# A change to a kernel

A Trainium2 kernel in raw Bass. Each change is traced through the code before it is run; then its result is given, and at the end why.

## The inputs

From the reference program:

~~~python
kernel_name = 'mk_perceiver_d2_seqx_r4_526a19'
~~~

The reference program's inputs, by name, type and shape:

~~~text
x: float32 [16, 64, 256]
ctx_1024: float32 [16, 256, 256]
fside_BxSxS2_0: float32 [16, 64, 256]
mask_BxSxS2_ik1: int32 [16, 64, 256]
L0_xattn_wq_k: float32 [256, 256]
L0_xattn_wq_b: float32 [256]
L0_xattn_wk_k: float32 [256, 256]
L0_xattn_wk_b: float32 [256]
L0_xattn_wv_k: float32 [256, 256]
L0_xattn_wv_b: float32 [256]
L0_xattn_wo_k: float32 [256, 256]
L0_xattn_wo_b: float32 [256]
L0_attn_Wq: float32 [256, 256]
L0_attn_bq: float32 [256]
L0_attn_Wk: float32 [256, 256]
L0_attn_bk: float32 [256]
L0_attn_Wv: float32 [256, 256]
L0_attn_bv: float32 [256]
L0_attn_Wr: float32 [256, 512]
L0_attn_br: float32 [512]
L0_attn_Wo: float32 [256, 256]
L0_attn_bo: float32 [256]
L0_ffn_gate_w: float32 [8, 256]
L0_ffn_gate_b: float32 [8]
L0_ffn_expert_w: float32 [8, 256, 256]
L0_ffn_expert_b: float32 [8, 256]
L1_xattn_W_q: float32 [256, 256]
L1_xattn_b_q: float32 [256]
L1_xattn_W_k: float32 [256, 256]
L1_xattn_b_k: float32 [256]
L1_xattn_W_v: float32 [256, 256]
L1_xattn_b_v: float32 [256]
L1_xattn_W_o: float32 [256, 256]
L1_xattn_b_o: float32 [256]
L1_attn_a_params: float32 [128]
L1_attn_B_w: float32 [256, 256]
L1_attn_C_w: float32 [256, 256]
L1_attn_D: float32 [256]
L1_ffn_norm1_w: float32 [256]
L1_ffn_Wq: float32 [256, 256]
L1_ffn_Wk: float32 [256, 64]
L1_ffn_Wv: float32 [256, 64]
L1_ffn_Wo: float32 [256, 256]
L1_ffn_norm2_w: float32 [256]
L1_ffn_router_w: float32 [256, 8]
L1_ffn_router_b: float32 [8]
L1_ffn_W1: float32 [8, 256, 1024]
L1_ffn_b1: float32 [8, 1024]
L1_ffn_W2: float32 [8, 256, 1024]
L1_ffn_b2: float32 [8, 1024]
L1_ffn_W3: float32 [8, 1024, 256]
L1_ffn_b3: float32 [8, 256]
~~~

## The kernel

This version passes the check below. Parts that the changes do not touch are left out, as marked.

~~~python
from contextlib import ExitStack
import numpy as np
import concourse.bass as bass
from concourse import mybir
F32 = mybir.dt.float32
F16 = mybir.dt.float16
I32 = mybir.dt.int32
U32 = mybir.dt.uint32
ALU = mybir.AluOpType
ACT = mybir.ActivationFunctionType
AX = mybir.AxisListType
P = 128
SEQS, SEQ, D = 16, 64, 256
KEYS = 256
TOKENS = SEQS * SEQ
TILES = TOKENS // P
DC = D // P
HEADS, DH = 16, 16
PAIRS = HEADS // 2
ROT = 32
EXPERTS = 8
FF = 1024
# ... lines 23 to 25 left out
PIECE = 512
PIECES = DC * 2 * FF // PIECE + FT * D // PIECE
# ... lines 28 to 41 stand in the diff
    "ffn": {"gate_w": 16, "gate_b": 8, "we": 4096, "be": 16},
    "xa1": {"wq": 512, "wk": 512, "wv": 512, "wo": 512, "bq": 2, "bk": 2, "bv": D, "bo": D},
# ... lines 44 to 50 stand in the diff
    def __init__(self, sem, base):
        self.sem, self.base = sem, base
def hold(eng, signal, n):
    if isinstance(n, int) and n <= 0:
        return
    eng.wait_ge(signal.sem, n + (signal.base + CREDIT))
# ... lines 57 to 71 left out
        self.eng, self.sem, self.n = eng, sem, 0
    def link(self, ins):
        ins.then_inc(self.sem, 1)
        self.n += 1
        self.eng.wait_ge(self.sem, self.n)
    def mark(self, ins):
        ins.then_inc(self.sem, 1)
        self.n += 1
    def join(self):
        self.eng.wait_ge(self.sem, self.n)
    def restart(self):
        if self.n:
            self.join()
            self.eng.sem_clear(self.sem)
            self.n = 0
def build(nc, t):
    ctx = ExitStack()
    with ctx:
        def sb(name, cols, dt=F32):
            return ctx.enter_context(nc.sbuf_tensor(name, [P, cols], dt))
        def sem(name):
            return ctx.enter_context(nc.semaphore(name))
        W = {}
        arena = sb("arena", RING * PIECES * PIECE)
        taken = 0
        for pack, fields in PACKS.items():
# ... lines 98 to 110 left out
        ident = W["const"]["ident"]
# ... lines 112 to 115 left out
        xn = sb("xn", D)
# ... lines 117 to 121 left out
        half = sb("half", 3)
        junk = sb("junk", D)
        probs = sb("probs", 2 * PAIRS * KEYS)
        pt = sb("pt", 2 * PAIRS * 2 * P)
        ctx_t = sb("ctx_t", 2 * DC * KEYS)
# ... lines 127 to 130 left out
        kbuf = sb("kbuf", 4 * 1024, F16)
        vbuf = sb("vbuf", 4 * 512, F16)
        qbuf = sb("qbuf", 4 * 2048, F16)
# ... lines 134 to 139 left out
        k32, q32 = kbuf[:, :].bitcast(F32), qbuf[:, :].bitcast(F32)[:, 0:512]
        v32, pt32 = vbuf[:, :].bitcast(F32), pt
        spare = qbuf[:, :].bitcast(F32)
# ... lines 143 to 156 left out
        xs = sb("xs", 2 * DC * P)
# ... lines 158 to 166 left out
        blocks, keys, turns = q32, k32[:, 0:256], k32[:, 512:1024]
# ... lines 168 to 172 left out
        hot = sb("hot", TILES * EXPERTS)
        hot2 = sb("hot2", TILES * EXPERTS)
# ... lines 175 to 177 left out
        ones = sb("ones", P)
        half_ident = sb("half_ident", P, F16)
        two = sb("two", 1)
        wb = sb("wb", DC * D)
        cg = sb("cg", DC * D)
# ... lines 183 to 190 left out
        rot2 = sb("rot2", 2 * D)
        vsum = rot
        comb = sb("comb", TILES * EXPERTS)
        combT = gateT
        wgt = sb("wgt", TILES * 4)
        ring = [arena[:, i * PIECES * PIECE:(i + 1) * PIECES * PIECE].bitcast(F16).rearrange("p (j n) -> p j n", j=PIECES)
                for i in range(RING)]
# ... lines 198 to 216 stand in the diff
        AB = ps[:, 2048:3072]
# ... lines 218 to 224 stand in the diff
            out = {}
# ... lines 226 to 242 left out
        G = {
            "ln": signals(rows_turned),
            "xa0": signals({**cross_counts, "weighted": 2 * SEQS, **each(8 * SEQS, "masked powered"), "negated": SEQS}),
            "sa": signals({**inner_counts, **each(TILES, "r_projected r_taken biased")}),
            "ffn": signals({**rows_turned, **each(TILES, "projected resid"), "expert": 16 * CHUNKS,
                            "relued": 16 * CHUNKS, "added": 14 * CHUNKS}),
# ... lines 249 to 269 left out
        routed, placed, ranked, scattered = sem("routed"), sem("placed"), sem("ranked"), sem("scattered")
        weights_in = [sem(f"weights_in{s}") for s in range(RING)]
        weights_ready, biases_in = sem("weights_ready"), sem("biases_in")
        rows_in = [sem(f"rows_in{s}") for s in range(AHEAD)]
        rows_turned_, x_taken, hidden_done, silued, gated_done = (
# ... lines 275 to 290 stand in the diff
        def value_slot(st, i):
            return tile(v32, i % 4) if st == "la" else v32[:, (i % 2) * 512:(i % 2) * 512 + D]
# ... lines 293 to 296 left out
        XA1_PIECES = 2 * INNER_STEPS + 2 * (TILES + 1)
# ... lines 298 to 304 stand in the diff
                sp.sem_inc(counter, CREDIT)
# ... lines 306 to 308 left out
            for name in ("const", "xa0"):
                sp.dma_start(W[name]["whole"], t[name]).then_inc(loaded[name][0], 16)
            def load_context(st, b):
                hold(sp, G[st]["c_split"], b - 1)
                sp.sem_inc(sp_passed, 1)
                src = t["ctx"][bass.ds(b, 1), :, :].rearrange("b p n -> (b p) n")
                sp.dma_start(contexts[b % 2], src).then_inc(ctx_loaded[b % 2], 16)
            def load_gp_turned(b):
                hold(sp, G["xa0"]["pt_dve"], 2 * b - 2)
                sp.sem_inc(sp_passed, 1)
                src = t["gp_turned"][bass.ds(b, 1), :, :].rearrange("b p n -> (b p) n")
# ... lines 320 to 345 left out
            for name in ("xa1", "la", "moe"):
                sp.dma_start(W[name]["whole"], t[name]).then_inc(loaded[name][0], 16)
# ... lines 348 to 359 left out
            for b in range(2):
# ... lines 361 to 367 stand in the diff
                pass_piece(c)
            for k in range(XA1_STEPS):
                if k == 0:
                    load_context("xa1", 2)
                if k + 3 < SEQS:
# ... lines 373 to 378 stand in the diff
                sp.dma_start(ring[e % RING], w_parts[e * PIECES:(e + 1) * PIECES, :, :].rearrange("j p n -> p j n"))\
                  .then_inc(weights_in[e % RING], 16)
            for s in range(2):
                sp.wait_ge(piece_stored[s], 16 * EXPERTS * PIECES // 2)
# ... lines 383 to 393 stand in the diff
                hold(sp, G["blocks"]["summed"], before)
                sp.sem_inc(sp_passed, 1)
# ... lines 396 to 405 stand in the diff
            def turn_rows(g, h):
# ... lines 407 to 426 left out
                last.then_inc(g["projected"].sem, 1)
# ... lines 428 to 555 left out
                    last.then_inc(g["projected"].sem, 1)
# ... lines 557 to 685 left out
                    last.then_inc(g["projected"].sem, 1)
# ... lines 687 to 791 left out
                    last.then_inc(g["projected"].sem, 1)
# ... lines 793 to 833 left out
                    last.then_inc(g["summed"].sem, 1)
# ... lines 835 to 845 left out
                    last.then_inc(g["projected"].sem, 1)
# ... lines 847 to 863 left out
                        turn_rope(k - 4)
# ... lines 865 to 889 stand in the diff
                if b >= 1:
                    pe.wait_ge(x_taken, b)
# ... lines 892 to 897 stand in the diff
                at = pe.value_load(place_of[0:1, b:b + 1], min_val=0, max_val=(RING - 1) * 2 * PIECES * PIECE)
                return e, weight_cols[:, bass.ds(at, 2 * PIECES * PIECE)]
            def hidden(b, e, weights):
                pe.wait_ge(chosen_, b + 1)
                if b >= 1:
                    pe.wait_ge(silued, 2 * b)
# ... lines 904 to 910 stand in the diff
                for j in range(4):
                    bank = S[:, j * 512:(j + 1) * 512]
                    for k in range(DC):
                        hi, lo = (block_x[:, b % 2, (2 * part + k) * P:(2 * part + k + 1) * P] for part in range(2))
                        o = (k * 4 + j) * 2 * PIECE
                        w_hi, w_lo = weights[:, o:o + PIECE], weights[:, o + PIECE:o + 2 * PIECE]
# ... lines 917 to 919 left out
                    if j % 2 == 1:
                        last.then_inc(hidden_done, 1)
            def turn_hidden(b):
                for hf in range(2):
                    pe.wait_ge(gated_done, 2 * b + hf + 1)
# ... lines 925 to 955 stand in the diff
                    down(b - 2, held[b - 2][1])
        @block.scalar
        def _(act):
# ... lines 959 to 963 left out
            def copy_turned(g, h):
                hold(act, g["turned"], h + 1)
                act.activation(XT[:, :, bass.ts(h, P)], C[:, 0:256].rearrange("p (c n) -> p c n", c=DC), ACT.Copy)\
                   .then_inc(g["xt"].sem, 1)
# ... lines 968 to 1040 left out
            def inner(st, scale):
# ... lines 1042 to 1059 left out
                def copy_rows(i):
                    hold(act, g["turned"], i + 1)
# ... lines 1062 to 1068 stand in the diff
                    hold(act, g["rstd"], i)
# ... lines 1070 to 1140 left out
            if "la" in RUN:
                inner("la", LA_SCALE)
            act.wait_ge(routed, 1)
            act.activation(wgt[:, 8:16], wgt[:, 0:8], ACT.Exp).then_inc(prep_act, 1)
            def load_rows(b):
                act.dma_start(block_rows[:, b % AHEAD, :], x_rows[b * BLOCK:(b + 1) * BLOCK, :])\
                   .then_inc(rows_in[b % AHEAD], 16)
            def take_rows(b):
# ... lines 1149 to 1171 stand in the diff
                    for hf in range(2):
                        if b >= 1:
# ... lines 1174 to 1179 stand in the diff
                        if b >= 3:
                            hold(act, G["blocks"]["summed"], b - 2)
                        r = slice(hf * 512, (hf + 1) * 512)
                        act.activation(hid[:, (b - 1) % 2, 0, r], AB[:, r], ACT.Copy).then_inc(hid_hi, 1)
# ... lines 1184 to 1186 left out
        def _(pool):
            chain = Chain(pool, pool_chain)
            for i, value in enumerate((-0.5, LN_EPS, RMS_EPS)):
                pool.memset(half[:, i:i + 1], value).then_inc(made, 1)
            pool.memset(ones[:, :], 1.0).then_inc(made, 1)
            pool.wait_ge(made, 4)
# ... lines 1193 to 1198 stand in the diff
                pool.tensor_tensor(out, temp, half[:, 0:1], ALU.pow).then_inc(g[signal].sem, 1)
# ... lines 1200 to 1242 left out
                    pool.tensor_tensor(lo, contexts[b % 2], hi, ALU.subtract).then_inc(g["c_split"].sem, 1)
# ... lines 1244 to 1294 left out
            def inner(st):
                g, w, prev = G[st], W[st], G[PREV[st]]
                pool.wait_ge(*loaded[st])
                for k in range(INNER_STEPS):
# ... lines 1299 to 1301 left out
                    if live(k, 3, TILES):
                        if st == "sa":
                            root_of_variance(g, k - 3)
                        else:
                            inverse_root(g, k - 3, 2, mv[:, 0:1], "squared", "rstd", rstd2[:, (k - 3) % 2:(k - 3) % 2 + 1])
                            pool.tensor_tensor(tile(x, k - 3), tile(x, k - 3), tile(xn_all, k - 3), ALU.add)\
                                .then_inc(g["summed_up"].sem, 1)
# ... lines 1309 to 1315 stand in the diff
                    else:
# ... lines 1317 to 1323 left out
            if "sa" in RUN:
                inner("sa")
                pool.wait_ge(*loaded["xa1"])
# ... lines 1327 to 1416 left out
            pool.wait_ge(cleared, 16)
            pool.wait_ge(routed, 3)
# ... lines 1419 to 1432 stand in the diff
            K = W["const"]
# ... lines 1434 to 1442 left out
            def add_output(g, h, src):
# ... lines 1444 to 1446 left out
                dve.tensor_tensor(tile(x, h), src, tile(x, h), ALU.add).then_inc(g["resid"].sem, 1)
# ... lines 1448 to 1641 left out
                        chain.mark(dve.tensor_scalar(part, both[b][:, :, 0, :], K["par_x"][:, 0:1], None, ALU.mult))
# ... lines 1643 to 1694 left out
            def by_tile(v):
                return v.rearrange("p (t e) -> p t e", e=8)
            def tiles_of(row):
                return row.unsqueeze(1).broadcast_to([P, TILES, 8])
# ... lines 1699 to 1718 left out
                    chain.mark(dve.tensor_tensor(by_tile(dst[:, :]), tiles_of(K["iota"][:, 0:8]),
                                                 by_tile(topf[:, :])[:, :, rank:rank + 1].broadcast_to([P, TILES, 8]),
                                                 ALU.is_equal))
# ... lines 1722 to 1743 left out
                    dve.tensor_tensor(total, total, relu[:, a % 4, :], ALU.add).then_inc(g["added"].sem, 1)
# ... lines 1745 to 1770 left out
            if "ssm" in RUN:
# ... lines 1772 to 1789 left out
                for k in range(TILES + 3):
                    if live(k, 3, TILES):
                        i = k - 3
                        hold(dve, g["rstd"], i + 1)
                        dve.tensor_scalar(tile(xn_all, i), tile(x, i), mv_pair[:, 2 * (i % 4):2 * (i % 4) + 1],
                                          rstd_pair[:, i % 4:i % 4 + 1], ALU.subtract, ALU.mult).then_inc(g["normed"].sem, 1)
# ... lines 1796 to 1806 left out
                    if live(k, 2, TILES):
                        i = k - 2
                        add_output(g, i, S[:, 1024 + (i % 2) * 512:1024 + (i % 2) * 512 + D])
# ... lines 1810 to 1815 stand in the diff
            dve.wait_ge(*loaded["moe"])
            dve.wait_ge(prep_mm, 6)
            chain.link(dve.tensor_tensor(by_tile(logit[:, :]), by_tile(S[:, 768:832]), tiles_of(w["router_b"]), ALU.add))
# ... lines 1819 to 1827 left out
            tops, found = by_tile(top[:, :]), by_tile(topf[:, :])
            for rank, dst in ((0, hot), (1, hot2)):
# ... lines 1830 to 1849 stand in the diff
            chain.link(dve.tensor_scalar(owners, owners, float(EXPERTS - 1), None, ALU.min))
# ... lines 1851 to 1853 left out
            chain.link(dve.tensor_scalar(sixth, owners, float(2 * RING), -RING * slot_cols, ALU.is_ge, ALU.mult))
# ... lines 1855 to 1904 stand in the diff
                        dve.wait_ge(silued, 2 * b + hf + 1)
# ... lines 1906 to 1914 stand in the diff
                        if b >= 3:
# ... lines 1916 to 1939 stand in the diff
    p = np.arange(P)
    c = {"ident": np.eye(P)}
    par = (p[:, None] // DH) % 2 == np.arange(2)[None, :]
    c["par_x"] = par
# ... lines 1944 to 1950 stand in the diff
    c["halves"] = (p % 32)[:, None] // EXPERTS == np.arange(2)[None, :]
# ... lines 1952 to 1954 left out
    half = D // 2
# ... lines 1956 to 1973 left out
def pack(name, parts):
    fields = PACKS[name]
    return np.ascontiguousarray(np.concatenate(
        [np.asarray(parts[f]).reshape(P, fields[f]).astype(np.float32, copy=False) for f in fields], axis=1))
def lay_out(v):
# ... lines 1979 to 1996 left out
    by_tile = lambda r: r.reshape(-1, 2, 4, 2, ROT).transpose(0, 1, 3, 2, 4).reshape(-1, 4 * P)
# ... lines 1998 to 2010 left out
    wk = f["Wk"].reshape(D, 4, DH)[:, groups].reshape(D, D)
# ... lines 2012 to 2024 stand in the diff
        .reshape(EXPERTS * PIECES, P, PIECE)
    return {n: np.ascontiguousarray(a) for n, a in out.items()}
def program(nc, arrays):
# ... lines 2028 to 2037 stand in the diff
    from concourse.bass_utils import run_bass_kernel_spmd as run
    nc = bacc.Bacc("TRN2", target_bir_lowering=False, num_devices=1)
# ... lines 2040 to 2044 stand in the diff
~~~

## The check

Each version is built for the chip and then run in the instruction-level simulator with its race detector on. The run must end, and the outputs must be finite and agree with the reference within bounds. A version can fail by a data race, a semaphore race, a deadlock, NaN or inf, wrong values, a read of memory that it has not written, or a refusal by the build. The simulator fills memory that was never written with NaN and refuses most reads of bytes that still belong to an earlier tile.

## Change 1, to the kernel above

~~~diff
--- before.py
+++ after.py
@@ -28,14 +28,16 @@
 BLOCK = 128
 BLOCKS = (2 * TOKENS + EXPERTS * (BLOCK - 1)) // BLOCK
 RING = 3
-AHEAD = 8
+AHEAD = 7
+FAST = 3
+ROW = 2 * D + 8
 LN_EPS, RMS_EPS = 1e-5, 1e-6
 CREDIT = 1
 BIG = 3.0e38
 INNER_STEPS = TILES + 4
 SA_SCALE, LA_SCALE = (DH + ROT) ** -0.5, DH ** -0.5
 PACKS = {
-    "const": {"ident": P, "par_x": 2, "par_s": 2, "par_o": 32, "iota": 24, "causal": SEQ, "tri": P, "cos": P, "sin": P,
+    "const": {"ident": P, "par_x": 2, "par_s": 2, "par_o": 32, "iota": P, "ids": TILES, "junk": 1, "causal": SEQ, "tri": P, "cos": P, "sin": P,
               "before": P, "steps": 8, "lane": 1, "halves": 2},
     "xa0": {"wq": 512, "wk": 512, "wv": 512, "wo": 512, "bq": 2, "bk": 2, "bv": D, "bo": D},
     "sa": {"wq": 512, "wk": 512, "wr": 1024, "wv": 512, "wo": 512, "bq": 4, "bk": 2, "br": 4, "bv": D, "bo": D},
@@ -44,7 +46,7 @@
     "ssm": {"bw": 512, "ct": 512, "a": 1, "d": DC},
     "four": {"fwd": 512, "inv": 512, "sines": P},
     "la": {"wq": 512, "wk": 512, "wv": 512, "wo": 512, "norm1": D, "norm2": D},
-    "moe": {"router_w": 16, "router_b": 8, "b3": D},
+    "moe": {"router_w": 16, "router_b": 8},
 }
 STAGED = ("xa0", "sa", "ffn", "xa1", "ssm", "four", "la")
 class Signal:
@@ -198,19 +200,28 @@
         weight_cols = arena[:, :].bitcast(F16)
         piece_in = sb("piece_in", 2 * PIECE)
         piece_out = sb("piece_out", 4 * PIECE, F16)
-        row_parts = [probs[:, o:o + 1024].bitcast(F16) for o in (1024, 3072)]
+        half_before, half_ones = sb("half_before", P, F16), sb("half_ones", P, F16)
+        row_regions = [probs[:, 1024:1804], probs[:, 3072:3852], pt[:, 3072:3852]]
+        def row_part(i):
+            at = i // 3 * (ROW // 2)
+            return row_regions[i % 3][:, at:at + ROW // 2].bitcast(F16)
         slots, owner = neg[:, 64:64 + 2 * TILES].bitcast(U32), neg[:, 0:24].bitcast(I32)
         place_of, ends_of = neg[:, 24:48].bitcast(I32), neg[:, 48:56].bitcast(I32)
-        block_rows = qbuf[:, 4096:4096 + AHEAD * 2 * D].rearrange("p (s n) -> p s n", s=AHEAD)
+        block_rows = qbuf[:, 4096:4096 + AHEAD * ROW].rearrange("p (s n) -> p s n", s=AHEAD)
+        row_tags = spare[:, 2048:2048 + AHEAD * ROW // 2].rearrange("p (s n) -> p s n", s=AHEAD)[:, :, D:D + 4]
         block_x = qbuf[:, 2048:2048 + 2 * 512].rearrange("p (s n) -> p s n", s=2)
         gated = ctx_t
-        hidden_rows = probs[:, 0:2 * FF].rearrange("p (s n) -> p s n", s=2)
+        hidden_rows = [probs[:, o:o + FF] for o in (0, 2048)]
+        one_hot = [b[:, :].bitcast(F16).rearrange("p (t n) -> p t n", n=BLOCK) for b in (xs, rot2, wb)]
         hid = pt[:, :].bitcast(F16)[:, 0:4 * FF].rearrange("p (s a n) -> p s a n", s=2, a=2)
-        choice = vbuf[:, 1024:1024 + 2 * BLOCK].rearrange("p (s n) -> p s n", s=2)
-        bias_rows, bias_rest, biases = qbuf[:, 0:512], probs[:, 2048:2560], probs[:, 2560:3072]
+        choice = vbuf[:, 1024:1024 + 4 * BLOCK].rearrange("p (s n) -> p s n", s=4)
+        bias_rows, bias_rest, biases = cg[:, :].bitcast(F16)[:, 0:768], probs[:, 2048:2816], ctx_t[:, 0:768]
         block_out = vbuf[:, :].bitcast(F32)[:, 0:2 * D].rearrange("p (s n) -> p s n", s=2)
-        fetched = pt[:, :].rearrange("p (s n) -> p s n", n=D)
         route = kbuf[:, :].bitcast(F32)[:, 64:704]
+        tags = k32[:, 736:768].rearrange("p (t n) -> p t n", n=4)
+        row_weight, is_first, is_empty = k32[:, 768:772], k32[:, 772:773], k32[:, 773:774]
+        row_of = k32[:, 776:780].bitcast(U32)
+        near = [k32[:, 784 + i * 8:792 + i * 8] for i in range(5)]
         owners = route[:, 96:120]
         ps = ctx.enter_context(nc.psum_tensor("ps", [P, 8 * 512], F32))
         S = ps[:, 0:2048]
@@ -218,7 +229,7 @@
         M = ps[:, 3072:3584]
         C = ps[:, 3584:4096]
         sums = [ps[:, o:o + D] for o in (3072, 3584)]
-        turned_rows = M[:, 0:256].bitcast(F16)
+        turned_rows, gathered = M[:, 0:256].bitcast(F16), M
         block_sums = C[:, 0:D]
         shared = {}
         def signals(counts):
@@ -275,16 +286,14 @@
             sem(n) for n in ("block_turned", "block_x", "block_hidden", "block_silu", "block_gated"))
         biases_split, chosen_, h_turned, hid_hi, hid_lo, out_taken = (
             sem(n) for n in ("biases_split", "block_chosen", "block_h_turned", "block_hid_hi", "block_hid_lo", "block_taken"))
-        out_stored = [sem(f"out_stored{s}") for s in range(2)]
-        fetch_done = [sem(f"fetch_done{s}") for s in range(TILES)]
-        finished, cleared = sem("finished"), sem("cleared")
+        x_stored, prepared, added, hot_ready = (sem(n) for n in ("x_stored", "row_prepared", "rows_added", "hot_ready"))
+        cleared = sem("cleared")
         dve_chain, pool_chain = sem("dve_chain"), sem("pool_chain")
         dve_passed, pool_passed, act_passed, sp_passed = (sem(e + "_passed") for e in ("dve", "pool", "act", "sp"))
         made = sem("made")
         prep_mm, prep_dve, prep_act = sem("prep_mm"), sem("prep_dve"), sem("prep_act")
         tables, logits_taken = sem("tables"), sem("logits_taken")
         turn_tables, d_spread = sem("turn_tables"), sem("d_spread")
-        stored = sem("stored")
         block = ctx.enter_context(nc.Block())
         def tile(ap, h):
             return ap[:, bass.ts(h, D)]
@@ -298,7 +307,7 @@
         XA1_STEPS = SEQS + 1
         LA_PIECES = XA1_PIECES + 2 * XA1_STEPS
         LA_EXTRA = EXPERTS * PIECES - LA_PIECES - INNER_STEPS
-        w_parts, x_rows, y_rows = t["w_parts"], t["x_rows"], t["y_rows"]
+        w_parts, x_rows = t["w_parts"], t["x_rows"]
         @block.sync
         def _(sp):
             for counter, _ in shared.values():
@@ -361,7 +370,7 @@
                 load_context("xa1", b)
             sp.wait_ge(made, 6)
             sp.dma_start(x_rows.rearrange("(b p) n -> p b n", p=BLOCK),
-                         piece_out[:, 0:2 * D].unsqueeze(1).broadcast_to([BLOCK, BLOCKS, 2 * D])).then_inc(cleared, 16)
+                         piece_out[:, 0:ROW].unsqueeze(1).broadcast_to([BLOCK, BLOCKS, ROW])).then_inc(cleared, 16)
             load_piece(0)
             load_piece(1)
             for c in range(XA1_PIECES):
@@ -373,6 +382,8 @@
                     load_context("xa1", k + 3)
                 pass_piece(XA1_PIECES + 2 * k)
                 pass_piece(XA1_PIECES + 2 * k + 1)
+            hold(sp, G["xa1"]["c_split"], SEQS)
+            sp.dma_start(biases, t["b12"]).then_inc(biases_in, 16)
             for c in range(LA_PIECES, EXPERTS * PIECES):
                 pass_piece(c)
             def load_expert(e):
@@ -383,11 +394,17 @@
             load_expert(0)
             load_expert(1)
             hold(sp, G["la"]["xt"], TILES)
-            sp.dma_start(biases, t["b12"]).then_inc(biases_in, 16)
             load_expert(2)
+            hold(sp, G["la"]["summed_up"], TILES)
+            sp.dma_start(t["out"][0:TOKENS, :].rearrange("(i p) n -> p i n", p=P),
+                         x[:, :].rearrange("p (i n) -> p i n", n=D)).then_inc(x_stored, 16)
+            sp.dma_start(t["out"][TOKENS:TOKENS + P, :], x[:, 0:D]).then_inc(x_stored, 16)
             for e in range(RING):
                 sp.wait_ge(weights_in[e], 16)
                 sp.sem_inc(weights_ready, 1)
+            sp.wait_ge(scattered, 16 * 2 * TILES)
+            for b in range(AHEAD):
+                sp.dma_start(block_rows[:, b, :], x_rows[b * BLOCK:(b + 1) * BLOCK, :]).then_inc(rows_in[b], 16)
             sp.wait_ge(routed, 2)
             for e in range(RING, EXPERTS):
                 before = sp.value_load(ends_of[0:1, e - RING:e - RING + 1], min_val=0, max_val=BLOCKS)
@@ -396,10 +413,7 @@
                 load_expert(e)
                 sp.wait_ge(weights_in[e % RING], 16 * (e // RING + 1))
                 sp.sem_inc(weights_ready, 1)
-            for i in range(TILES):
-                sp.wait_ge(finished, i + 1)
-                sp.dma_start(t["out"][:, i * D:(i + 1) * D], x[:, i * D:(i + 1) * D]).then_inc(stored, 16)
-            sp.wait_ge(stored, 16 * TILES)
+            sp.wait_ge(added, 16 * BLOCKS)
         @block.tensor
         def _(pe):
             pe.wait_ge(*loaded["const"])
@@ -865,25 +879,15 @@
             if "la" in RUN:
                 inner("la")
             w = W["moe"]
+            pe.wait_ge(made, 8)
             pe.wait_ge(prep_dve, 6)
-            chosen = route[:, 0:64]
-            pe.matmul(S[:, 512:576], W["const"]["before"], chosen, start=True, stop=False)
+            chosen = kbuf[:, 128:192]
+            pe.matmul(S[:, 512:576], half_before[:, :], chosen, start=True, stop=False)
             for i in range(TILES - 1):
                 later = chosen[:, i * 8:(i + 1) * 8].unsqueeze(1).broadcast_to([P, TILES - 1 - i, 8])
-                pe.matmul(S[:, 512 + (i + 1) * 8:576].rearrange("p (t e) -> p t e", e=8), ones[:, :], later,
+                pe.matmul(S[:, 512 + (i + 1) * 8:576].rearrange("p (t e) -> p t e", e=8), half_ones[:, :], later,
                           start=False, stop=i == TILES - 2)
-            pe.matmul(S[:, 1024:1032], ones[:, :], route[:, 64:72], start=True, stop=True).then_inc(ranked, 1)
-            pe.wait_ge(prep_dve, 7)
-            for i in range(TILES):
-                last = pe.transpose(AB[0:8, i * P:(i + 1) * P], comb[:, i * 8:(i + 1) * 8], ident)
-            last.then_inc(prep_mm, 1)
-            pe.wait_ge(prep_dve, 8)
-            for i in range(TILES):
-                if i >= 2:
-                    pe.wait_ge(prep_dve, 8 + i - 1)
-                pe.matmul(sums[i % 2], combT[0:8, i * P:(i + 1) * P], w["b3"][0:8, :],
-                          start=True, stop=True).then_inc(prep_mm, 1)
-            pe.wait_ge(prep_dve, 8 + TILES)
+            pe.matmul(S[:, 1024:1088], half_ones[:, :], chosen, start=True, stop=True).then_inc(ranked, 1)
             ident16 = half_ident[:, :]
             def turn_block(b):
                 pe.wait_ge(rows_in[b % AHEAD], 16 * (b // AHEAD + 1))
@@ -892,6 +896,15 @@
                 for q in range(4):
                     last = pe.transpose(turned_rows[:, q * P:(q + 1) * P],
                                         block_rows[:, b % AHEAD, q * P:(q + 1) * P], ident16)
+                last.then_inc(rows_turned_, 1)
+            def gather(b):
+                pe.wait_ge(hot_ready, b + 1)
+                if b >= 1:
+                    pe.wait_ge(x_taken, b)
+                for q in range(4):
+                    for i in range(TILES):
+                        last = pe.matmul(gathered[:, q * P:(q + 1) * P], row_part(i)[:, q * P:(q + 1) * P],
+                                         one_hot[b][:, i, :], start=i == 0, stop=i == TILES - 1)
                 last.then_inc(rows_turned_, 1)
             def find_weights(b):
                 e = pe.value_load(owner[0:1, b:b + 1], min_val=0, max_val=EXPERTS - 1)
@@ -904,7 +917,7 @@
                     pe.wait_ge(gated_done, 2 * b)
                 for j in range(4):
                     r = slice(32 * j, 32 * j + 32)
-                    pe.matmul(S[:, j * 512:(j + 1) * 512], choice[r, b % 2, :], bias_rows[r, :],
+                    pe.matmul(S[:, j * 512:(j + 1) * 512], choice[r, b % 4, :], bias_rows[r, 0:512],
                               start=True, stop=False, skip_group_check=True)
                 pe.wait_ge(x_taken, b + 1)
                 pe.wait_ge(weights_ready, e + 1)
@@ -925,31 +938,36 @@
                     if b >= 1:
                         pe.wait_ge(hid_lo, 2 * b - 1 + hf)
                     for f in range(4 * hf, 4 * hf + 4):
-                        last = pe.transpose(AB[:, f * P:(f + 1) * P], hidden_rows[:, b % 2, f * P:(f + 1) * P], ident)
+                        last = pe.transpose(AB[:, f * P:(f + 1) * P], hidden_rows[b % 2][:, f * P:(f + 1) * P], ident)
                     last.then_inc(h_turned, 1)
             def down(b, weights):
                 pe.wait_ge(hid_lo, 2 * b + 2)
                 if b >= 1:
                     pe.wait_ge(out_taken, b)
+                pe.matmul(block_sums, choice[0:32, b % 4, :], bias_rows[0:32, 512:768], start=True, stop=False)
                 for f in range(FT):
                     hi, lo = (hid[:, b % 2, part, f * P:(f + 1) * P] for part in range(2))
                     o = (8 + f // 2) * 2 * PIECE + (f % 2) * D
                     w_hi, w_lo = weights[:, o:o + D], weights[:, o + PIECE:o + PIECE + D]
-                    pe.matmul(block_sums, hi, w_hi, start=f == 0, stop=False)
+                    pe.matmul(block_sums, hi, w_hi, start=False, stop=False)
                     pe.matmul(block_sums, lo, w_hi, start=False, stop=False)
                     last = pe.matmul(block_sums, hi, w_lo, start=False, stop=f == FT - 1)
                 last.then_inc(G["blocks"]["summed"].sem, 1)
-            pe.wait_ge(made, 5)
+            hold(pe, G["la"]["row_lo"], TILES)
+            gather(0)
             pe.wait_ge(routed, 2)
             pe.wait_ge(biases_split, 1)
-            turn_block(0)
             held = {}
             for b in range(BLOCKS + 2):
-                if b + 1 < BLOCKS:
+                if FAST < b + 1 < BLOCKS:
                     turn_block(b + 1)
                 if b < BLOCKS:
                     held[b] = find_weights(b)
                     hidden(b, *held[b])
+                if b + 1 < FAST:
+                    gather(b + 1)
+                if b + 1 == FAST:
+                    turn_block(b + 1)
                 if 1 <= b <= BLOCKS:
                     turn_hidden(b - 1)
                 if b >= 2:
@@ -1062,7 +1080,7 @@
                     act.activation(XT[:, :, i * P:(i + 1) * P], C[:, 256:512].rearrange("p (c n) -> p c n", c=DC),
                                    ACT.Copy).then_inc(g["xt"].sem, 1)
                 def take_high(i):
-                    act.activation(row_parts[i % 2][:, (i // 2) * 2 * D:(i // 2) * 2 * D + D], xn[:, :], ACT.Copy)\
+                    act.activation(row_part(i)[:, 0:D], xn[:, :], ACT.Copy)\
                        .then_inc(g["row_hi"].sem, 1)
                 def square(i):
                     hold(act, g["resid"], i + 1)
@@ -1149,23 +1167,19 @@
                 act.wait_ge(rows_turned_, b + 1)
                 if b >= 2:
                     act.wait_ge(hidden_done, 2 * b - 2)
-                act.activation(block_x[:, b % 2, :], turned_rows, ACT.Copy).then_inc(x_taken, 1)
+                act.activation(block_x[:, b % 2, :], gathered if b < FAST else turned_rows, ACT.Copy).then_inc(x_taken, 1)
+            def take_sums(b):
+                hold(act, G["blocks"]["summed"], b + 1)
+                act.wait_ge(prepared, 2 * b + 2)
+                if b >= 2:
+                    act.wait_ge(added, 16 * (b - 1))
+                act.activation(block_out[:, b % 2, :], block_sums, ACT.Copy, scale=row_weight[:, b % 4:b % 4 + 1])\
+                   .then_inc(out_taken, 1)
                 if b + AHEAD < BLOCKS:
                     load_rows(b + AHEAD)
-            def take_sums(b):
-                hold(act, G["blocks"]["summed"], b + 1)
-                if b >= 2:
-                    act.wait_ge(out_stored[b % 2], 16 * (b // 2))
-                act.activation(block_out[:, b % 2, :], block_sums, ACT.Copy).then_inc(out_taken, 1)
-                act.wait_ge(out_taken, b + 1)
-                act.dma_start(y_rows[b * BLOCK:(b + 1) * BLOCK, :], block_out[:, b % 2, :])\
-                   .then_inc(out_stored[b % 2], 16)
-            act.wait_ge(scattered, 16 * 2 * TILES)
-            for b in range(AHEAD):
-                load_rows(b)
             take_rows(0)
             for b in range(BLOCKS + 2):
-                if b + 1 < BLOCKS:
+                if FAST < b + 1 < BLOCKS:
                     take_rows(b + 1)
                 if b < BLOCKS:
                     act.wait_ge(hidden_done, 2 * b + 1)
@@ -1174,6 +1188,8 @@
                             act.wait_ge(gated_done, 2 * b - 1 + hf)
                         r = slice(hf * 512, (hf + 1) * 512)
                         act.activation(gated[:, r], S[:, r], ACT.Silu).then_inc(silued, 1)
+                if b + 1 <= FAST:
+                    take_rows(b + 1)
                 if 1 <= b <= BLOCKS:
                     for hf in range(2):
                         act.wait_ge(h_turned, 2 * b - 1 + hf)
@@ -1193,6 +1209,8 @@
             pool.wait_ge(*loaded["const"])
             pool.tensor_copy(half_ident[:, :], ident).then_inc(made, 1)
             pool.memset(piece_out[:, 0:2 * PIECE], 0.0).then_inc(made, 1)
+            pool.tensor_copy(half_before[:, :], W["const"]["before"]).then_inc(made, 1)
+            pool.tensor_copy(half_ones[:, :], ones[:, :]).then_inc(made, 1)
             def inverse_root(g, h, eps, source, waited, signal, out=rstd[:, :], temp=var[:, :]):
                 hold(pool, g[waited], h + 1)
                 chain.link(pool.tensor_tensor(temp, source, half[:, eps:eps + 1], ALU.add))
@@ -1309,7 +1327,7 @@
                     if live(k, 4, TILES) and st == "la":
                         i = k - 4
                         hold(pool, g["row_hi"], i + 1)
-                        own = row_parts[i % 2][:, (i // 2) * 2 * D:(i // 2 + 1) * 2 * D]
+                        own = row_part(i)[:, 0:2 * D]
                         pool.tensor_tensor(own[:, D:], xn[:, :], own[:, 0:D], ALU.subtract).then_inc(g["row_lo"].sem, 1)
                     if st == "sa":
                         pieces = range(2 * k, 2 * k + 2)
@@ -1419,14 +1437,14 @@
             for i in range(TILES):
                 for rank in range(2):
                     pool.indirect_dma_start(x_rows[:, :], bass.IndirectOffsetOnAxis(ap=slots[:, 2 * i + rank:2 * i + rank + 1], axis=0),
-                                            row_parts[i % 2][:, i // 2 * 2 * D:(i // 2 + 1) * 2 * D], None).then_inc(scattered, 16)
-            for s in range(2):
-                pool.wait_ge(out_stored[s], 16 * ((BLOCKS + 1 - s) // 2))
-            for i in range(TILES):
-                for rank in range(2):
-                    pool.indirect_dma_start(fetched[:, 2 * i + rank, :], None, y_rows[:, :],
-                                            bass.IndirectOffsetOnAxis(ap=slots[:, 2 * i + rank:2 * i + rank + 1], axis=0))\
-                        .then_inc(fetch_done[i], 16)
+                                            row_part(i), None).then_inc(scattered, 16)
+            pool.wait_ge(x_stored, 32)
+            for b in range(BLOCKS):
+                pool.wait_ge(out_taken, b + 1)
+                if b >= 1:
+                    pool.wait_ge(added, 16 * b)
+                pool.indirect_dma_start(t["out"][:, :], bass.IndirectOffsetOnAxis(ap=row_of[:, b % 4:b % 4 + 1], axis=0),
+                                        block_out[:, b % 2, :], None, compute_op=ALU.add).then_inc(added, 16)
         @block.vector
         def _(dve):
             chain = Chain(dve, dve_chain)
@@ -1810,6 +1828,14 @@
                         chain.link(dve.bn_stats(stat6[:, :], tile(x, i)))
                         dve.bn_aggr(mv_pair[:, 2 * (i % 4):2 * (i % 4) + 2], stat6[:, :]).then_inc(g["stats"].sem, 1)
                     chain.restart()
+            hold(dve, G["ssm"]["projected"], TILES)
+            dve.wait_ge(biases_in, 16)
+            chain.link(dve.tensor_copy(bias_rows, biases))
+            chain.link(dve.tensor_tensor(bias_rest, biases, bias_rows, ALU.subtract))
+            chain.link(dve.tensor_scalar(bias_rest, bias_rest, K["halves"][:, 1:2], None, ALU.mult))
+            dve.scalar_tensor_tensor(out=bias_rows, in0=bias_rows, scalar=K["halves"][:, 0:1], in1=bias_rest,
+                                     op0=ALU.mult, op1=ALU.add).then_inc(biases_split, 1)
+            dve.wait_ge(biases_split, 1)
             if "la" in RUN:
                 inner("la", LA_SCALE)
             w = W["moe"]
@@ -1830,20 +1856,44 @@
                 chain.mark(dve.tensor_tensor(by_tile(dst[:, :]), tiles_of(K["iota"][:, 0:8]),
                                              found[:, :, rank:rank + 1].broadcast_to([P, TILES, 8]), ALU.is_equal))
             chain.join()
-            chosen, per_tile = route[:, 0:64], route[:, 64:72]
-            chain.link(dve.tensor_tensor(chosen, hot[:, :], hot2[:, :], ALU.add))
-            dve.tensor_reduce(per_tile, chosen.rearrange("p (t e) -> p e t", e=8), AX.X, ALU.add).then_inc(prep_dve, 1)
+            chosen, total = kbuf[:, 128:192], route[:, 64:72]
+            dve.tensor_tensor(chosen, hot[:, :], hot2[:, :], ALU.add).then_inc(prep_dve, 1)
             dve.tensor_tensor(wgt[:, 0:8], tops[:, :, 1], tops[:, :, 0], ALU.subtract).then_inc(routed, 1)
             dve.wait_ge(ranked, 1)
             above, blocks_of, ends, starts = route[:, 128:192], route[:, 72:80], route[:, 80:88], route[:, 88:96]
-            chain.link(dve.tensor_tensor(by_tile(above), S[:, 1024:1032].unsqueeze(2).broadcast_to([P, 8, 8]),
+            chain.link(dve.tensor_reduce(total, S[:, 1024:1088].rearrange("p (t e) -> p e t", e=8), AX.X, ALU.add))
+            chain.link(dve.tensor_tensor(by_tile(above), total.unsqueeze(2).broadcast_to([P, 8, 8]),
                                          tiles_of(K["steps"]), ALU.is_gt))
             chain.link(dve.tensor_reduce(blocks_of, by_tile(above), AX.X, ALU.add))
             chain.link(dve.tensor_tensor_scan(ends, ones[:, 0:8], blocks_of, 0.0, ALU.mult, ALU.add))
             chain.mark(dve.tensor_tensor(starts, ends, blocks_of, ALU.subtract))
+            place = route[:, 384:448]
+            chain.join()
+            chain.link(dve.scalar_tensor_tensor(out=by_tile(place), in0=tiles_of(starts), scalar=float(BLOCK),
+                                                in1=by_tile(S[:, 512:576]), op0=ALU.mult, op1=ALU.add))
+            spots = route[:, 576:592].rearrange("p (t r) -> p t r", r=2)
+            for rank, src in ((0, hot), (1, hot2)):
+                picked = route[:, 448 + rank * 64:512 + rank * 64]
+                chain.link(dve.tensor_tensor(picked, place, src[:, :], ALU.mult))
+                chain.mark(dve.tensor_reduce(spots[:, :, rank], by_tile(picked), AX.X, ALU.add))
+            chain.join()
+            def spread_spots(b):
+                apart, first_at, second_at, mine, at = near
+                chain.mark(dve.tensor_scalar(first_at, spots[:, :, 0], float(-BLOCK * b), None, ALU.add))
+                chain.mark(dve.tensor_scalar(second_at, spots[:, :, 1], float(-BLOCK * b), None, ALU.add))
+                chain.link(dve.tensor_tensor(apart, spots[:, :, 0], spots[:, :, 1], ALU.subtract))
+                chain.link(dve.scalar_tensor_tensor(out=mine, in0=first_at, scalar=float(BLOCK), in1=apart,
+                                                    op0=ALU.is_lt, op1=ALU.mult))
+                if b >= 1:
+                    chain.link(dve.scalar_tensor_tensor(out=mine, in0=first_at, scalar=0.0, in1=mine,
+                                                        op0=ALU.is_ge, op1=ALU.mult))
+                chain.link(dve.tensor_tensor(at, mine, second_at, ALU.add))
+                dve.tensor_tensor(one_hot[b], K["iota"].unsqueeze(1).broadcast_to([P, TILES, BLOCK]),
+                                  at.unsqueeze(2).broadcast_to([P, TILES, BLOCK]), ALU.is_equal).then_inc(hot_ready, 1)
+            spread_spots(0)
             past = route[:, 192:384]
             chain.link(dve.tensor_tensor(by_tile(past), ends.unsqueeze(1).broadcast_to([P, 24, 8]),
-                                         K["iota"].unsqueeze(2).broadcast_to([P, 24, 8]), ALU.is_le))
+                                         K["iota"][:, 0:24].unsqueeze(2).broadcast_to([P, 24, 8]), ALU.is_le))
             chain.link(dve.tensor_reduce(route[:, 96:120], by_tile(past), AX.X, ALU.add))
             third, sixth = route[:, 592:616], route[:, 616:640]
             slot_cols = float(2 * PIECES * PIECE)
@@ -1855,50 +1905,45 @@
             chain.link(dve.tensor_tensor(third, third, sixth, ALU.add))
             dve.scalar_tensor_tensor(out=place_of[:, :], in0=owners, scalar=slot_cols, in1=third,
                                      op0=ALU.mult, op1=ALU.add).then_inc(routed, 1)
-            dve.wait_ge(routed, 2)
-            place = route[:, 384:448]
-            chain.link(dve.scalar_tensor_tensor(out=by_tile(place), in0=tiles_of(starts), scalar=float(BLOCK),
-                                                in1=by_tile(S[:, 512:576]), op0=ALU.mult, op1=ALU.add))
-            spots = route[:, 576:592].rearrange("p (t r) -> p t r", r=2)
-            for rank, src in ((0, hot), (1, hot2)):
-                picked = route[:, 448 + rank * 64:512 + rank * 64]
-                chain.link(dve.tensor_tensor(picked, place, src[:, :], ALU.mult))
-                chain.mark(dve.tensor_reduce(spots[:, :, rank], by_tile(picked), AX.X, ALU.add))
+            def choose_biases(b):
+                if b >= 4:
+                    hold(dve, G["blocks"]["summed"], b - 3)
+                dve.tensor_scalar(choice[:, b % 4, :], owners[:, b:b + 1].broadcast_to([P, P]), K["lane"], None,
+                                  ALU.is_equal).then_inc(chosen_, 1)
+            choose_biases(0)
+            dve.wait_ge(prep_act, 2)
+            chain.mark(dve.tensor_copy(tags[:, :, 0], K["ids"]))
+            chain.mark(dve.tensor_copy(tags[:, :, 1], found[:, :, 0]))
+            chain.link(dve.tensor_scalar(wgt[:, 16:24], wgt[:, 8:16], 1.0, None, ALU.add))
+            chain.link(dve.reciprocal(wgt[:, 24:32], wgt[:, 16:24]))
+            chain.link(dve.tensor_tensor(tags[:, :, 3], wgt[:, 8:16], wgt[:, 24:32], ALU.mult))
+            chain.link(dve.tensor_tensor(tags[:, :, 2], wgt[:, 24:32], tags[:, :, 3], ALU.subtract))
+            for r, region in enumerate(row_regions):
+                own = (TILES + 2 - r) // 3
+                chain.mark(dve.tensor_copy(region.rearrange("p (t n) -> p t n", n=ROW // 2)[:, 0:own, D:D + 4],
+                                           tags[:, r::3, :]))
             chain.join()
             dve.tensor_copy(slots[:, :], route[:, 576:592]).then_inc(routed, 1)
-            dve.wait_ge(prep_act, 2)
-            chain.link(dve.tensor_scalar(wgt[:, 16:24], wgt[:, 8:16], 1.0, None, ALU.add))
-            chain.link(dve.reciprocal(wgt[:, 24:32], wgt[:, 16:24]))
-            chain.link(dve.tensor_tensor(wgt[:, 16:24], wgt[:, 8:16], wgt[:, 24:32], ALU.mult))
-            for dst, wi in ((hot, 24), (hot2, 16)):
-                chain.mark(dve.tensor_tensor(by_tile(dst[:, :]), by_tile(dst[:, :]),
-                                             wgt[:, wi:wi + 8].unsqueeze(2).broadcast_to([P, 8, 8]), ALU.mult))
-            chain.join()
-            dve.tensor_tensor(comb[:, :], hot[:, :], hot2[:, :], ALU.add).then_inc(prep_dve, 1)
-            dve.wait_ge(prep_mm, 7)
-            dve.tensor_copy(combT[0:8, :], AB[0:8, 0:TOKENS]).then_inc(prep_dve, 1)
-            hold(dve, G["la"]["summed_up"], TILES)
-            for i in range(TILES):
-                dve.wait_ge(prep_mm, 8 + i)
-                dve.tensor_tensor(tile(x, i), sums[i % 2], tile(x, i), ALU.add).then_inc(prep_dve, 1)
-            dve.wait_ge(prep_dve, 8 + TILES)
             chain.restart()
-            dve.wait_ge(scattered, 16 * 2 * TILES)
-            dve.wait_ge(biases_in, 16)
-            chain.link(dve.tensor_copy(bias_rows, biases))
-            chain.link(dve.tensor_tensor(bias_rest, biases, bias_rows, ALU.subtract))
-            chain.link(dve.tensor_scalar(bias_rest, bias_rest, K["halves"][:, 1:2], None, ALU.mult))
-            dve.scalar_tensor_tensor(out=bias_rows, in0=bias_rows, scalar=K["halves"][:, 0:1], in1=bias_rest,
-                                     op0=ALU.mult, op1=ALU.add).then_inc(biases_split, 1)
-            def choose_biases(b):
-                if b >= 2:
-                    dve.wait_ge(hidden_done, 2 * b - 2)
-                dve.tensor_scalar(choice[:, b % 2, :], owners[:, b:b + 1].broadcast_to([P, P]), K["lane"], None,
-                                  ALU.is_equal).then_inc(chosen_, 1)
-            choose_biases(0)
-            for b in range(BLOCKS + 1):
+            def prepare(b):
+                dve.wait_ge(rows_in[b % AHEAD], 16 * (b // AHEAD + 1))
+                if b >= 4:
+                    dve.wait_ge(out_taken, b - 3)
+                    dve.wait_ge(added, 16 * (b - 3))
+                tag, s = row_tags[:, b % AHEAD, :], b % 4
+                chain.mark(dve.tensor_tensor(is_first, tag[:, 1:2], owners[:, b:b + 1], ALU.is_equal))
+                chain.link(dve.tensor_scalar(is_empty, tag[:, 0:1], 0.0, K["junk"], ALU.is_equal, ALU.mult))
+                dve.tensor_scalar(row_weight[:, s:s + 1], tag[:, 2:3], is_first, tag[:, 3:4], ALU.mult, ALU.add)\
+                   .then_inc(prepared, 1)
+                dve.scalar_tensor_tensor(out=row_of[:, s:s + 1], in0=is_empty, scalar=-1.0, in1=tag[:, 0:1],
+                                         op0=ALU.add, op1=ALU.add).then_inc(prepared, 1)
+                dve.wait_ge(prepared, 2 * b + 2)
+                chain.restart()
+            for b in range(BLOCKS + 2):
                 if b + 1 < BLOCKS:
                     choose_biases(b + 1)
+                if b + 1 < FAST:
+                    spread_spots(b + 1)
                 if b < BLOCKS:
                     dve.wait_ge(hidden_done, 2 * b + 2)
                     for hf in range(2):
@@ -1906,9 +1951,9 @@
                         if b >= 2:
                             dve.wait_ge(h_turned, 2 * b - 3 + hf)
                         r = slice(hf * 512, (hf + 1) * 512)
-                        dve.tensor_tensor(hidden_rows[:, b % 2, r], S[:, 1024 + hf * 512:1024 + (hf + 1) * 512], gated[:, r],
+                        dve.tensor_tensor(hidden_rows[b % 2][:, r], S[:, 1024 + hf * 512:1024 + (hf + 1) * 512], gated[:, r],
                                           ALU.mult).then_inc(gated_done, 1)
-                if b >= 1:
+                if 1 <= b <= BLOCKS:
                     for hf in range(2):
                         r = slice(hf * 512, (hf + 1) * 512)
                         dve.wait_ge(hid_hi, 2 * b - 1 + hf)
@@ -1916,24 +1961,14 @@
                             hold(dve, G["blocks"]["summed"], b - 2)
                         dve.tensor_tensor(hid[:, (b - 1) % 2, 1, r], AB[:, r], hid[:, (b - 1) % 2, 0, r],
                                           ALU.subtract).then_inc(hid_lo, 1)
-            weights = wgt[:, 16:32].rearrange("p (r t) -> p r t", r=2)
-            for i in range(TILES):
-                dve.wait_ge(fetch_done[i], 32)
-                xt = tile(x, i)
-                chain.link(dve.scalar_tensor_tensor(out=xt, in0=fetched[:, 2 * i, :], scalar=weights[:, 1, i:i + 1],
-                                                    in1=xt, op0=ALU.mult, op1=ALU.add))
-                dve.scalar_tensor_tensor(out=xt, in0=fetched[:, 2 * i + 1, :], scalar=weights[:, 0, i:i + 1],
-                                         in1=xt, op0=ALU.mult, op1=ALU.add).then_inc(finished, 1)
+                if b >= 2:
+                    prepare(b - 2)
 def channels_first(w):
     return w.reshape(DC, P, -1).transpose(1, 0, 2)
 def column(b):
     return b.reshape(DC, P).T
 def rows(b):
     return np.broadcast_to(b, (P, b.shape[-1]))
-def padded(a):
-    out = np.zeros((P, a.shape[1]), a.dtype)
-    out[:a.shape[0]] = a
-    return out
 def by_parity(wo):
     return wo.reshape(PAIRS, 2, DH, D).transpose(0, 2, 1, 3).reshape(P, 2, D)
 def constants():
@@ -1944,7 +1979,9 @@
     c["par_o"] = p[:, None] // SEQ == np.arange(2 * DH)[None, :] // DH
     rot_par = ((p[:, None] - 2 * DH) // ROT) % 2 == np.arange(2)[None, :]
     c["par_s"] = np.where(p[:, None] < 2 * DH, par, rot_par)
-    c["iota"] = np.tile(np.arange(24), (P, 1))
+    c["iota"] = np.tile(np.arange(P), (P, 1))
+    c["ids"] = np.arange(TILES)[None, :] * P + p[:, None] + 1
+    c["junk"] = (TOKENS + 1 + p)[:, None]
     c["steps"] = np.tile(BLOCK * np.arange(8), (P, 1))
     c["before"] = p[:, None] < p[None, :]
     c["lane"] = np.where(p % 32 < 2 * EXPERTS, p % EXPERTS, -1)[:, None]
@@ -2012,13 +2049,13 @@
     wv = f["Wv"].reshape(D, 4, DH)[:, groups].reshape(D, D)
     out["la"] = pack("la", {"wq": channels_first(f["Wq"]), "wk": channels_first(wk), "wv": channels_first(wv),
                             "wo": channels_first(f["Wo"]), "norm1": rows(f["norm1_w"]), "norm2": rows(f["norm2_w"])})
-    biases = np.zeros((4, 32, 512), np.float32)
+    biases = np.zeros((4, 32, 768), np.float32)
     for half in range(2):
-        biases[:, half * EXPERTS:(half + 1) * EXPERTS] = \
+        biases[:, half * EXPERTS:(half + 1) * EXPERTS, 512:] = f["b3"]
+        biases[:, half * EXPERTS:(half + 1) * EXPERTS, 0:512] = \
             np.concatenate([f["b1"], f["b2"]], axis=1).reshape(EXPERTS, 4, 512).transpose(1, 0, 2)
-    out["b12"] = biases.reshape(P, 512)
-    out["moe"] = pack("moe", {"router_w": channels_first(f["router_w"]), "router_b": rows(f["router_b"]),
-                              "b3": padded(f["b3"])})
+    out["b12"] = biases.reshape(P, 768)
+    out["moe"] = pack("moe", {"router_w": channels_first(f["router_w"]), "router_b": rows(f["router_b"])})
     both = np.concatenate([f["W1"], f["W2"]], axis=2).reshape(EXPERTS, DC, P, 4, PIECE).transpose(0, 1, 3, 2, 4)
     w3 = f["W3"].reshape(EXPERTS, FT // 2, 2, P, D).transpose(0, 1, 3, 2, 4)
     out["w"] = np.concatenate([both.reshape(EXPERTS, 8, P, PIECE), w3.reshape(EXPERTS, 4, P, PIECE)], axis=1)\
@@ -2028,10 +2065,9 @@
     t = {}
     for name, a in arrays.items():
         t[name] = nc.dram_tensor(f"in_{name}", a.shape, mybir.dt.from_np(a.dtype), kind="ExternalInput").ap()
-    t["out"] = nc.dram_tensor("out_x", (P, TILES * D), F32, kind="ExternalOutput").ap()
+    t["out"] = nc.dram_tensor("out_x", (TOKENS + P, D), F32, kind="ExternalOutput").ap()
     t["w_parts"] = nc.dram_tensor("w_parts", (EXPERTS * PIECES, P, 2 * PIECE), F16).ap()
-    t["x_rows"] = nc.dram_tensor("x_rows", (BLOCKS * BLOCK, 2 * D), F16).ap()
-    t["y_rows"] = nc.dram_tensor("y_rows", (BLOCKS * BLOCK, D), F32).ap()
+    t["x_rows"] = nc.dram_tensor("x_rows", (BLOCKS * BLOCK, ROW), F16).ap()
     build(nc, t)
 def kernel(**inputs):
     import concourse.bacc as bacc
@@ -2040,5 +2076,4 @@
     arrays = lay_out({n: np.asarray(a) for n, a in inputs.items()})
     program(nc, arrays)
     r = run(nc, [{f"in_{n}": a for n, a in arrays.items()}], core_ids=[0])
-    return np.ascontiguousarray(
-        r.results[0]["out_x"].reshape(P, TILES, D).transpose(1, 0, 2).reshape(SEQS, SEQ, D))
+    return np.ascontiguousarray(r.results[0]["out_x"][:TOKENS].reshape(SEQS, SEQ, D))
~~~

### Trace

1. The hunks in order:
- constants: AHEAD 8 to 7, FAST=3, ROW=520. `const` gains a wider `iota`, `ids` and `junk`; `moe` loses `b3`.
- views: three `row_regions` in probs/pt, `row_tags`, two `hidden_rows`, `one_hot` over xs/rot2/wb, four `choice` slots, biases 768 wide in cg/probs/ctx_t, tags and row tables in k32, and `gathered` = M.
- semaphores: x_stored, prepared, added and hot_ready replace out_stored, fetch_done, finished and stored.
- SP: earlier bias load, x stored to `out`, first seven row loads, final wait on `added`.
- PE: fp16 rank matmuls, gather(0..2), b3 inside `down`, combT/b3 pass removed.
- ACT: take_rows order, weighted take_sums, later load_rows.
- Pool: two fp16 constants, accumulating scatter.
- DVE: bias split before la, spread_spots, tags, prepare.
- host: output of 1152 rows, 768-wide biases.

2. Space. `const` grows by 104 + 8 + 1 = 113 floats, 452 bytes. `half_before` and `half_ones` add 512. `b3` removes 1024 from its pack. Growth is small wherever the packs live; the other names are views.

3. View bounds. Three rows of 260 floats fill 780; `probs[:, 3072:3852]` and `pt[:, 3072:3852]` lie inside 4096. `row_part` gives tiles 0,3,6 / 1,4,7 / 2,5, and `own = (TILES + 2 - r) // 3` gives 3, 3, 2, matching `tags[:, r::3, :]`. `block_rows` ends at fp16 column 4096+3640=7736 of 8192. `row_tags` starts at float 2048, the same byte, so floats 256..259 are fp16 columns 512..519. `hidden_rows` at probs 0:1024 and 2048:3072 miss the row regions, and `hid` ends at pt float 2048. `choice` is fp16 1024:1536, `block_out` 0:1024. Tags end at k32 768, `row_of` at 780, `near` at 824, past route's 704. No overlap.

4. Do the row tags survive? Tag 0 is an id 1..1024, exact in fp32. Cleared rows read `piece_out[:, 0:ROW]`, inside the memset of 1024 columns, so id 0 means empty. For an empty row `row_of` is 1025+p-1 = 1024+p, distinct per partition and below 1152; for a real row it is id-1. Indices inside one scatter are unique, since a block belongs to one expert and a token's two experts differ. The Trainium skill (DMA: Bandwidth & Descriptors) warns that repeated indices and overlapping accumulates lose additions; `pool.wait_ge(added, 16 * b)` serializes the scatters, and `pool.wait_ge(x_stored, 32)` waits for both initial stores, junk rows included. Issuing an accumulate from Pool is the legal route.

5. Weights. wgt 24:32 is 1/(1+exp) and tag 3 is the second weight; tag 2 is the difference. `tag2 * is_first + tag3` gives the first weight for the owner's first choice, otherwise the second. Empty rows get 0. `chain.link` on `is_empty` waits for the marked `is_first` too. The values match the old combination.

6. Rank matmuls. `chosen` is fp16 0/1 with fp16 `half_before`; sums up to 1023 are exact in fp32 PSUM. `made` is incremented eight times on Pool, so `pe.wait_ge(made, 8)` covers both copies, and SP's `made, 6` still follows the memset. prep_dve's sixth increment is now on the add that makes `chosen`. `total` reduces all eight tiles of S[1024:1088] after `ranked`. Is `place` early enough and complete? `starts` is marked, then `chain.join()`. The removed `routed, 2` wait guarded nothing that remains: `third` starts at route column 592, after `spots` 576:592.

7. spread_spots. For b=0, first_at<128 gives mine=apart, so at=first; otherwise at=second, which matches iota only inside 0..127. For b=1,2 the extra `is_ge` covers negatives. Links order each step; a later rewrite of `at` comes after several waited links. `hot_ready` reaches 1, 2, 3.

8. Gather. Out[feature, slot] = row_part.T @ one_hot, in the same q order as the transposes. M is one bank; each q group is finished before the next `start` clears bits, and the Trainium skill (PSUM) says bits, not data, are cleared. A one-hot product of an fp16 value is exact, so ACT's copy to fp16 loses nothing. Row data: `hold(pe, G["la"]["row_lo"], TILES)`; Pool held `row_hi` first. DVE's tag writes are columns 512..519, disjoint from the 0..511 PE reads.

9. Pipeline order. PE: gather 0, hidden 0, gather 1, hidden 1, gather 2, hidden 2, turn_block 3; from b=3, turn_block 4 precedes hidden 3. ACT: take 0, silu 0, take 1, silu 1, take 2, silu 2, take 3; at b=3, take 4 precedes silu 3. They agree. take_rows(4) overwrites block_x slot 0 after hidden_done 6, which is hidden(2). The last turn_block is 22, at b=21. No cycle.

10. Rows and tags ring. SP loads slots 0..6 after `scattered` 256. ACT loads b+7 in take_sums(b) after `prepared, 2 * b + 2`; DVE had waited `rows_in[b % AHEAD]`, and `summed` b+1 covers PE's read. Block 7 then lifts rows_in[0] to 32, so two in-flight loads never share a count.

11. prepare and take_sums. At trip b DVE runs prepare(b-2) after hid_lo of b-1, needing `rows_in` of block b-2 and, from block 4 on, out_taken b-5 and added 16(b-5). ACT's take_sums(b-2) needs that prepare and added 16(b-3). Its call line is left out; the loop bound BLOCKS + 2 fits b-2. Slot s of four is reused only after ACT's read (`out_taken`) and the scatter's read (`added`). At the end `added` is 16·23=368, what SP awaits. choose_biases(b+1) waits summed b-2, produced by PE at trip b-1. No deadlock.

12. b3 in `down`. `choice[0:32]` selects lanes e and 8+e; bias_rows there hold hi and lo. It starts the group, and all later matmuls use start=False. The slot waits on `summed`, so `down` has read it. The first 32-row matmul followed by 128-row ones is the form `hidden` also has.

13. Early biases. The DMA into `ctx_t[:, 0:768]` follows `c_split` SEQS, the same signal that frees a context slot in `load_context`. Whether `contexts` is ctx_t, and whether ssm, four or la touch ctx_t, cg, xs, wb, rot2 or pt 3072:3852 in that window, is in left-out lines. The printed `hold(dve, G["ssm"]["projected"], TILES)` is a guard for cg and probs. `gated` writes come after chosen_, hence after DVE's read of biases.

14. fp32 tags travel in rows typed fp16, so a low half may look like an fp16 NaN. No compute engine reads columns 512..519 as fp16: PE stops at 511 and DVE reads through the fp32 view. DMA is a plain byte move.

15. Nothing printed fails. The riskiest new access is the accumulating scatter on `out`, closed by the `x_stored, 32` and `added, 16 * b` waits. What remains are the buffer lifetimes in left-out stages (pt, cg, ctx_t), where a data race would be the likeliest fault. The forecast is a pass.

Verdict before the run: it passes the check (chance of passing: 70 in 100).

### Result

The version produced NaN or inf.

~~~text
NonfiniteError: probs has 12 nan elements, 0.018028846153846156%
~~~

## Trying a fix

The message reports 12 NaN elements in `probs`; 12 over 0.018028846153846156% is 66560 elements, that is 128 partitions times ROW = 520. That is one `row_part(i)` handed to the indirect scatter as F16. Columns 512..519 hold four fp32 tags. The ids and flags have zero low halves, but the two weights have arbitrary low bits: an all-ones fp16 exponent comes about once in 32, near 8 of 256. Step 14 saw those bits but called the DMA a plain byte move; the read is checked at its dtype. The change set it off by appending tags to an F16 row. A repair can type whole-row transfers so that every element is finite. F32 does: a pair of finite fp16 halves never has an all-ones fp32 exponent. `x_rows`, its clearing and both load sites need it too.

~~~diff
--- before.py
+++ after.py
@@ -203,11 +203,14 @@
         half_before, half_ones = sb("half_before", P, F16), sb("half_ones", P, F16)
         row_regions = [probs[:, 1024:1804], probs[:, 3072:3852], pt[:, 3072:3852]]
+        def row_words(i):
+            at = i // 3 * (ROW // 2)
+            return row_regions[i % 3][:, at:at + ROW // 2]
         def row_part(i):
-            at = i // 3 * (ROW // 2)
-            return row_regions[i % 3][:, at:at + ROW // 2].bitcast(F16)
+            return row_words(i).bitcast(F16)
         slots, owner = neg[:, 64:64 + 2 * TILES].bitcast(U32), neg[:, 0:24].bitcast(I32)
         place_of, ends_of = neg[:, 24:48].bitcast(I32), neg[:, 48:56].bitcast(I32)
         block_rows = qbuf[:, 4096:4096 + AHEAD * ROW].rearrange("p (s n) -> p s n", s=AHEAD)
-        row_tags = spare[:, 2048:2048 + AHEAD * ROW // 2].rearrange("p (s n) -> p s n", s=AHEAD)[:, :, D:D + 4]
+        block_words = spare[:, 2048:2048 + AHEAD * ROW // 2].rearrange("p (s n) -> p s n", s=AHEAD)
+        row_tags = block_words[:, :, D:D + 4]
         block_x = qbuf[:, 2048:2048 + 2 * 512].rearrange("p (s n) -> p s n", s=2)
         gated = ctx_t
@@ -371,5 +374,6 @@
             sp.wait_ge(made, 6)
             sp.dma_start(x_rows.rearrange("(b p) n -> p b n", p=BLOCK),
-                         piece_out[:, 0:ROW].unsqueeze(1).broadcast_to([BLOCK, BLOCKS, ROW])).then_inc(cleared, 16)
+                         piece_out[:, :].bitcast(F32)[:, 0:ROW // 2].unsqueeze(1)
+                         .broadcast_to([BLOCK, BLOCKS, ROW // 2])).then_inc(cleared, 16)
             load_piece(0)
             load_piece(1)
@@ -405,5 +409,5 @@
             sp.wait_ge(scattered, 16 * 2 * TILES)
             for b in range(AHEAD):
-                sp.dma_start(block_rows[:, b, :], x_rows[b * BLOCK:(b + 1) * BLOCK, :]).then_inc(rows_in[b], 16)
+                sp.dma_start(block_words[:, b, :], x_rows[b * BLOCK:(b + 1) * BLOCK, :]).then_inc(rows_in[b], 16)
             sp.wait_ge(routed, 2)
             for e in range(RING, EXPERTS):
@@ -1162,5 +1166,5 @@
             act.activation(wgt[:, 8:16], wgt[:, 0:8], ACT.Exp).then_inc(prep_act, 1)
             def load_rows(b):
-                act.dma_start(block_rows[:, b % AHEAD, :], x_rows[b * BLOCK:(b + 1) * BLOCK, :])\
+                act.dma_start(block_words[:, b % AHEAD, :], x_rows[b * BLOCK:(b + 1) * BLOCK, :])\
                    .then_inc(rows_in[b % AHEAD], 16)
             def take_rows(b):
@@ -1438,5 +1442,5 @@
                 for rank in range(2):
                     pool.indirect_dma_start(x_rows[:, :], bass.IndirectOffsetOnAxis(ap=slots[:, 2 * i + rank:2 * i + rank + 1], axis=0),
-                                            row_part(i), None).then_inc(scattered, 16)
+                                            row_words(i), None).then_inc(scattered, 16)
             pool.wait_ge(x_stored, 32)
             for b in range(BLOCKS):
@@ -2068,5 +2072,5 @@
     t["out"] = nc.dram_tensor("out_x", (TOKENS + P, D), F32, kind="ExternalOutput").ap()
     t["w_parts"] = nc.dram_tensor("w_parts", (EXPERTS * PIECES, P, 2 * PIECE), F16).ap()
-    t["x_rows"] = nc.dram_tensor("x_rows", (BLOCKS * BLOCK, ROW), F16).ap()
+    t["x_rows"] = nc.dram_tensor("x_rows", (BLOCKS * BLOCK, ROW // 2), F32).ap()
     build(nc, t)
 def kernel(**inputs):
~~~

Scatter, clearing and loads all move 260 F32 words, the same 1040 bytes per row, so no DMA casts. Fp16 pairs and fp32 tags are both finite as F32, while PE still reads fp16 columns 0..511. No semaphore count or space total moves. The risk is a fault after the scatter that the first one hid, in the accumulating scatter, the `added` waits or buffer lifetimes resting on left-out lines. A pass is likelier than not. Chance of passing: 77 in 100.

The patched version passed the check.

The pass confirms that typing the row moves as F32 removes the refusal; the patched version was not run on a chip. The patch quiets the check: the same 1040 bytes per row move, under the same waits, so it gives up nothing. The clearing, scatter and loads were tested only together. The cause says "ids and flags" and "two weights": tag 1 is the expert number `found[:, :, 0]`, and tag 2 is the difference of the weights. It also says that the ids have zero low halves, which is false for many ids above 256: an fp32 high half keeps seven mantissa bits, so id 257 has low half 0x8000. These low halves are only 0, 0x4000, 0x8000 or 0xC000, all finite as fp16, so the NaN elements still come from tags 2 and 3.

## Why change 1 failed

The deciding rule is that this simulator screens a DMA operand for NaN in the dtype of the view through which it is read, even where the DMA only copies bytes. The message does not state it; it follows from the count over 520 columns and from the passing run, which moves the same bytes as F32. Before the change a row part was `2 * D` fp16 columns, all written as finite fp16 highs and lows, so every element of the scatter was a number. Per the Trainium skill (DMA: Bandwidth & Descriptors) the default descriptor op is memcpy, and source and destination share a dtype, so only the checker objects (chip not run).

The trace in hindsight. Step 14 reached the exact bytes and dismissed them: "No compute engine reads columns 512..519 as fp16", "DMA is a plain byte move". The first sentence holds, and the second describes the transfer but not the check. The step ruled out the compute readers and assumed that a byte move is not screened for NaN, although the check lists "NaN or inf" as a failure of its own, beside wrong values. Estimating how often a weight's low half decodes as NaN would have shown that, over 128 partitions and two such tags per row part, a hit is nearly certain.

Step 4, which asks whether the row tags survive, tested their numerical values and the scatter indices, not the dtype under which the tags travel. Step 15's "Nothing printed fails" is therefore false: it named the accumulating scatter on `out` as the riskiest access and a data race in left-out stages as the likeliest fault, while the fault lies in the earlier, printed scatter into `x_rows`. The view bounds of step 3 hold.

To carry over. When a change packs fp32 fields into rows that a DMA moves under an fp16 type, check whether the halves of those values can decode as fp16 NaN or inf, because this simulator screens the operand in the dtype of the view through which it is read even where a chip would only copy bytes.
